# A change to a kernel

A Trainium2 kernel in raw Bass. Each change is traced through the code before it is run; then its result is given, and at the end why.

## The inputs

From the reference program:

~~~python
kernel_name = 'mk_gnn_ffn_d1_gnn_r32_94fe14'
~~~

The reference program's inputs, by name, type and shape:

~~~text
x: float32 [625, 512]
src: int32 [20000]
dst: int32 [20000]
L0_gnn_W: float32 [512, 512]
L0_gnn_b_w: float32 [512]
L0_gnn_a: float32 [1024]
L0_gnn_b_a: float32 []
L0_ffn_Wr: float32 [512, 8]
L0_ffn_br: float32 [8]
L0_ffn_W1: float32 [8, 512, 512]
L0_ffn_b1: float32 [8, 512]
L0_ffn_W2: float32 [8, 512, 512]
L0_ffn_b2: float32 [8, 512]
~~~

## The kernel

This version passes the check below. Parts that the changes do not touch are left out, as marked.

~~~python
from contextlib import ExitStack
import concourse.bass as bass
from concourse import mybir
F32 = mybir.dt.float32
BF16 = mybir.dt.bfloat16
I32 = mybir.dt.int32
U32 = mybir.dt.uint32
ALU = mybir.AluOpType
ACT = mybir.ActivationFunctionType
AX_X = mybir.AxisListType.X
N = 625
D = 512
E = 20000
NE = 8
NB = 5
BP = N // NB
KB = D // 128
EPS = 1e-5
SLOPE = 0.2
MAX_W = 3e38
MIN_DEN = 1e-38
CH = 128
NCH = -(-E // CH)
TAIL = E - (NCH - 1) * CH
STEP = N * CH // E
WIN = 24
BEFORE = 10
GN = 100
GC = GN // STEP
NG = -(-N // GN)
NP = NG * GN
GW = GN * NB
WC = WIN * NB
BAT = 5
NBAT = -(-NCH // BAT)
RB = 16
RING = RB * BAT
OHW = CH + WC
CAP = 128
ROUNDS = -(-N // CAP)
ROW = D + 5
GATE, TOK, MEAN, VAR, RSTD = D, D + 1, D + 2, D + 3, D + 4
HH = D // 2 + 1
FAR = 65536.0
BASE = 4096.0
NO_TOKEN = 1 << 20
WBUF = 4
def gnn_ffn(nc, x, src, dst, w_gnn, b_w, a, b_a, w_r, b_r, w1, b1, w2, b2, out):
    ctx = ExitStack()
    with ctx:
        def sb(name, shape, dt=F32):
            return ctx.enter_context(nc.sbuf_tensor(name, shape, dt))
        def sem(name):
            return ctx.enter_context(nc.semaphore(name))
        rows = sb("rows", [BP, NB, ROW])
        xn = sb("xn", [BP, NB, D])
        xnT = sb("xnT", [128, KB, N])
        hx = sb("hx", [BP, NB, D + 3])
        wexp_xsT = sb("wexp_xsT", [128, NB * NP])
        wexp = wexp_xsT[0:BP, :].rearrange("p (k n) -> p k n", k=NB)
        wt_fill = sb("wt_fill", [128, NB * NP])
        fill = wt_fill[:, 0:ROW]
        wt = wt_fill[0:BP, :].rearrange("p (k n) -> p k n", k=NB)
        e2_diag = sb("e2_diag", [BP, 2 * N])
        e2 = e2_diag[:, :].rearrange("p (s n) -> p s n", s=2)
        diag = e2_diag[:, 0:N].rearrange("p (k n) -> p k n", k=NB)
        wg = sb("wg", [128, KB, D + 2])
        a_bc = sb("a_bc", [128, 2, D])
        bw_bc = sb("bw_bc", [128, D + 2])
        ba_bc = sb("ba_bc", [128, 1])
# ... lines 71 to 84 left out
        edge_i = sb("edge_i", [128, 2, 2, CH], I32)
        edge_f = sb("edge_f", [128, 2, 2, CH])
        key_f = sb("key_f", [128, 2, 2, CH])
        hi_f = sb("hi_f", [128, 2, CH])
        keyT = sb("keyT", [128, 2, NCH])
# ... lines 90 to 98 left out
        ones_f = sb("ones_f", [128, 128])
        ones_b = sb("ones_b", [128, 128], BF16)
        zeros_b = sb("zeros_b", [128, 512], BF16)
        ident = sb("ident", [128, 128])
# ... lines 103 to 105 left out
        stats = sb("stats", [BP, 2, 6])
        mv = sb("mv", [BP, NB, 2])
        rstd1 = sb("rstd1", [BP, NB])
        vare = sb("vare", [BP, NB])
        minus_half = sb("minus_half", [BP, 1])
        junk = wexp_xsT[:, 0:D]
        s_low = sb("s_low", [BP, NB])
        minus_wr = sb("minus_wr", [BP, NE])
        den = sb("den", [BP, 2, 2])
        first_slot = sb("first_slot", [BP, NE])
        raw = sb("raw", [BP, NB, NE])
        lg = sb("lg", [BP, NB, NE])
        mx = sb("mx", [BP, NB])
# ... lines 119 to 128 left out
        slot_i = sb("slot_i", [BP, NB], I32)
        novr = sb("novr", [BP, 1])
        xs_dram = nc.dram_tensor("xs_dram", [NE * CAP, ROW], F32, kind="Internal").ap()
        pb = [ctx.enter_context(nc.psum_tensor(f"pb{i}", [128, 512], F32)) for i in range(8)]
        turn_bank = [pb[6], pb[7]]
        key_bank = pb[5]
        bad_sum = pb[4][0:1, 0:1]
        b1_ps = pb[4][:, 0:NE * KB]
        wr_ps = pb[4][0:BP, 64:64 + NE]
        h_bank = [(pb[0], pb[1]), (pb[2], pb[3])]
        sdst_bank = pb[6]
        sdst_last = pb[7][:, 0:BP]
        count_bank = [pb[4], pb[5], pb[0], pb[1], pb[2], pb[3], pb[4]]
# ... lines 142 to 146 left out
        xsT_bank = [pb[1], pb[2]]
        l1_bank = [(pb[3], pb[4]), (pb[5], pb[6])]
        l2_bank = [pb[7], pb[0]]
        x_loaded = [sem(f"x_loaded{b}") for b in range(NB)]
        edges_loaded = sem("edges_loaded")
        edges_padded = sem("edges_padded")
        wg_loaded = sem("wg_loaded")
        a_loaded = sem("a_loaded")
        small_loaded = sem("small_loaded")
        b2_loaded = sem("b2_loaded")
        w_loaded = [sem(f"w_loaded{e}") for e in range(NE)]
        fill_made = sem("fill_made")
        fill_stored = sem("fill_stored")
        pool_chain = sem("pool_chain")
        consts_made = sem("consts_made")
        dve_chain = sem("dve_chain")
        keys_made = sem("keys_made")
        keys_turned = sem("keys_turned")
        keys_copied = sem("keys_copied")
        bad_made = sem("bad_made")
        bad_summed = sem("bad_summed")
# ... lines 168 to 170 left out
        rstd_ready = sem("rstd_ready")
        xn_turned = sem("xn_turned")
        xnT_ready = sem("xnT_ready")
        sdst_done = sem("sdst_done")
        diag_ready = sem("diag_ready")
        s_low_ready = sem("s_low_ready")
        bw_ready = sem("bw_ready")
        wa_ready = sem("wa_ready")
        minus_wr_ready = sem("minus_wr_ready")
        wr_summed = sem("wr_summed")
        x2_ready = sem("x2_ready")
        shift_ready = sem("shift_ready")
        logits_done = sem("logits_done")
# ... lines 184 to 188 left out
        h_done = sem("h_done")
        h_copied = sem("h_copied")
# ... lines 191 to 223 left out
        out_written = sem("out_written")
        block = ctx.enter_context(nc.Block())
        def rows_of(t, b, w=D):
            return t[b * BP:(b + 1) * BP, 0:w]
        @block.sync
        def _(sp):
            sp.wait_ge(edges_padded, 2)
            ef = NCH - 1 - 128
            for s, t in enumerate((src, dst)):
                sp.dma_start(edge_i[:, s, 0, :], t[0:128 * CH].rearrange("(p c) -> p c", c=CH)).then_inc(edges_loaded, 16)
                sp.dma_start(edge_i[0:ef, s, 1, :],
                             t[128 * CH:(NCH - 1) * CH].rearrange("(p c) -> p c", c=CH)).then_inc(edges_loaded, 16)
                sp.dma_start(edge_i[ef:ef + 1, s, 1, 0:TAIL], t[(NCH - 1) * CH:E].unsqueeze(0)).then_inc(edges_loaded, 16)
            for b in range(NB):
                sp.dma_start(rows[:, b, 0:D], rows_of(x, b)).then_inc(x_loaded[b], 16)
            sp.dma_start(wg[:, :, 0:D], w_gnn.rearrange("(k p) n -> p k n", p=128)).then_inc(wg_loaded, 16)
            def load_weights(r, e):
                n = r * NE + e
                if not (isinstance(n, int) and n < WBUF):
                    sp.wait_ge(l2_done, n - WBUF + 1)
                sp.dma_start(w1_sb[:, e % WBUF, :, :],
                             w1[e].rearrange("(k p) f -> p k f", p=128)).then_inc(w_loaded[e], 16)
                sp.dma_start(w2_sb[:, e % WBUF, :, :],
                             w2[e].rearrange("(k p) f -> p k f", p=128)).then_inc(w_loaded[e], 16)
            def load_slots(r):
                sp.wait_ge(rows_scattered, (r + 1) * (16 * NB))
                for e in range(NE):
                    sp.dma_start(xs[:, e, :], xs_dram[e * CAP:(e + 1) * CAP, :]).then_inc(xs_loaded[e], 16)
            for e in range(WBUF):
                load_weights(0, e)
            sp.wait_ge(wt_done, NG)
            sp.dma_start(b2_bc, b2.partition_broadcast(128)).then_inc(b2_loaded, 16)
            load_slots(0)
            for e in range(WBUF, NE):
                load_weights(0, e)
            sp.wait_ge(over_flag, 1)
            more = sp.value_load(flags[0:1, 1:2])
            with sp.If(more != 0):
                with sp.Fori(1, ROUNDS) as r:
                    for e in range(WBUF):
                        load_weights(r, e)
                    sp.wait_ge(out_written, r * (16 * NE))
                    load_slots(r)
                    for e in range(WBUF, NE):
                        load_weights(r, e)
        @block.gpsimd
        def _(pool):
            chain = [0]
            def link(ins):
                chain[0] += 1
                ins.then_inc(pool_chain, 1)
                pool.wait_ge(pool_chain, chain[0])
            nc.gpsimd.memset(edge_i[:, 0, 1, :], -1).then_inc(edges_padded, 1)
            nc.gpsimd.memset(edge_i[:, 1, 1, :], N - 1).then_inc(edges_padded, 1)
            nc.gpsimd.memset(ones_f[:, :], 1.0)
            link(nc.gpsimd.memset(ident[:, :], 0.0))
            nc.gpsimd.affine_select(out=ident[:, :], in_=ident[:, :], compare_op=ALU.not_equal, fill=1.0,
                                    base=0, pattern=[[-1, 128]], channel_multiplier=1).then_inc(consts_made, 1)
            nc.gpsimd.iota(iota_b[:, :], pattern=[[1, CH]], base=0, channel_multiplier=0,
                           allow_small_or_imprecise_dtypes=True)
            nc.gpsimd.iota(shift[:, :], pattern=[[STEP * NB, NCH]], base=-BEFORE * NB, channel_multiplier=0,
                           allow_small_or_imprecise_dtypes=True).then_inc(consts_made, 1)
            def inv_std(b, which, var, to):
                pool.wait_ge(var_ready, which * NB + b + 1)
                link(nc.gpsimd.tensor_scalar(vare[:, b:b + 1], var, EPS, None, ALU.add))
                nc.gpsimd.tensor_tensor(to, vare[:, b:b + 1], minus_half[:, :], ALU.pow).then_inc(rstd_ready, 1)
            link(nc.gpsimd.memset(minus_half[:, :], -0.5))
            for b in range(NB):
                inv_std(b, 0, mv[:, b, 1:2], rstd1[:, b:b + 1])
            nc.gpsimd.memset(zeros_b[:, :], 0.0)
            nc.gpsimd.memset(ones_b[:, :], 1.0).then_inc(consts_made, 1)
            nc.gpsimd.memset(wexp[:, :, N:NP], 0.0)
            nc.gpsimd.memset(hx[:, :, D + 2:D + 3], 1.0).then_inc(consts_made, 1)
            nc.gpsimd.memset(fill[:, :], 0.0).then_inc(pool_chain, 1)
            chain[0] += 1
            pool.wait_ge(pool_chain, chain[0])
            nc.gpsimd.memset(fill[:, TOK:TOK + 1].bitcast(I32), NO_TOKEN).then_inc(fill_made, 1)
            nc.gpsimd.iota(rows[:, :, TOK:TOK + 1].bitcast(I32), pattern=[[BP, NB], [0, 1]], base=0, channel_multiplier=1)
            nc.gpsimd.iota(first_slot[:, :], pattern=[[CAP, NE]], base=-int(BASE), channel_multiplier=0,
# ... lines 303 to 335 left out
            scatter_out(0)
            pool.wait_ge(out_written, 16 * NE)
            pool.wait_ge(over_flag, 1)
            more = pool.value_load(flags[0:1, 1:2])
            with pool.If(more != 0):
                with pool.Fori(1, ROUNDS) as r:
                    for b in range(NB):
                        scatter_rows(r, b)
                    scatter_out(r)
                    pool.wait_ge(out_written, r * (16 * NE) + 16 * NE)
                nc.gpsimd.engine_nop()
        @block.scalar
        def _(act):
            act.dma_start(a_bc[:, :, :], a.rearrange("(t n) -> t n", t=2).partition_broadcast(128)).then_inc(a_loaded, 16)
            act.dma_start(bw_bc[:, 0:D], b_w.partition_broadcast(128)).then_inc(a_loaded, 16)
            act.dma_start(ba_bc[:, :], b_a.partition_broadcast(128)).then_inc(a_loaded, 16)
            act.dma_start(wr_sb[:, :, :], w_r.rearrange("(k p) n -> p k n", p=128)).then_inc(small_loaded, 16)
            act.dma_start(br_bc[:, :], b_r.partition_broadcast(BP)).then_inc(small_loaded, 16)
            act.dma_start(b1_row[:, :], b1.rearrange("e (k p) -> (e k) p", p=128)).then_inc(small_loaded, 16)
            act.wait_ge(keys_turned, 1)
            nc.scalar.copy(keyT[:, :, :], key_bank[:, 0:2 * NCH].rearrange("p (s c) -> p s c", s=2)).then_inc(keys_copied, 1)
            for b in range(NB):
                act.wait_ge(xn_turned, b + 1)
                nc.scalar.copy(xnT[:, :, b * BP:(b + 1) * BP],
                               turn_bank[b % 2][:, 0:KB * BP].rearrange("p (k n) -> p k n", k=KB)).then_inc(xnT_ready, 1)
            act.wait_ge(b1_turned, 1)
            nc.scalar.copy(b1T[:, :], b1_ps).then_inc(b1T_ready, 1)
            act.wait_ge(fill_made, 1)
            act.dma_start(xs_dram.rearrange("(e p) r -> p e r", p=CAP),
                          fill[:, :].unsqueeze(1).to_broadcast([128, NE, ROW])).then_inc(fill_stored, 16)
            for k in range(NB):
                act.wait_ge(h_done, k + 1)
                for t in range(2):
                    last = nc.scalar.copy(hx[:, k, t * HH:(t + 1) * HH], h_bank[k % 2][t][0:BP, 0:HH])
                last.then_inc(h_copied, 1)
            act.wait_ge(sdst_done, 1)
            n0 = 4 * BP
            for k in range(NB):
                act.wait_ge(s_low_ready, k + 1)
                nc.scalar.activation(wexp[:, k, 0:n0], sdst_bank[0:BP, 0:n0], ACT.Exp, bias=hx[:, k, D + 1:D + 2])
                nc.scalar.activation(wexp[:, k, n0:N], sdst_last[0:BP, :], ACT.Exp,
                                     bias=hx[:, k, D + 1:D + 2]).then_inc(exp_done, 1)
                if k >= 2:
                    act.wait_ge(wexp_ready, k - 1)
                nc.scalar.activation(e2[:, k % 2, 0:n0], sdst_bank[0:BP, 0:n0], ACT.Exp,
                                     bias=s_low[:, k:k + 1], scale=SLOPE)
                nc.scalar.activation(e2[:, k % 2, n0:N], sdst_last[0:BP, :], ACT.Exp,
                                     bias=s_low[:, k:k + 1], scale=SLOPE).then_inc(exp_done, 1)
            def copy_x2T(b):
                act.wait_ge(xn2_turned, b + 1)
                nc.scalar.copy(xnT[:, :, b * BP:(b + 1) * BP],
                               turn2_bank[b % 2][:, 0:KB * BP].rearrange("p (k n) -> p k n", k=KB)).then_inc(xn2T_ready, 1)
            def gate(b):
                act.wait_ge(shift_ready, b + 1)
                nc.scalar.activation(gate_e[:, b, :], shifted[:, b, :], ACT.Exp,
                                     accum_out=gsum[:, b:b + 1]).then_inc(gates_exp, 1)
            for b in range(NB):
                copy_x2T(b)
                gate(b)
            def round_act(r):
                for e in range(NE):
                    def n(back=0):
                        return r * NE + e + 1 - back
                    act.wait_ge(xs_turned, n())
                    if not (isinstance(r, int) and e < 2):
                        act.wait_ge(l1_done, n(2))
                    nc.scalar.copy(xsT[:, e % 2, :, :],
                                   xsT_bank[e % 2][:, :].rearrange("p (k n) -> p k n", k=KB)).then_inc(xsT_ready, 1)
                    if e >= 1:
                        relu(r, e - 1)
                relu(r, NE - 1)
            def relu(r, e):
                act.wait_ge(l1_half, r * NE + e + 1)
                if not (isinstance(r, int) and e < 2):
                    act.wait_ge(l2_done, r * NE + e - 1)
                for f in range(2):
                    last = nc.scalar.activation(h1T[:, e % 2, f, :], l1_bank[e % 2][0][:, f * CAP:(f + 1) * CAP], ACT.Relu,
                                                bias=b1T[:, e * KB + f:e * KB + f + 1])
                last.then_inc(relu_act, 1)
            round_act(0)
            act.wait_ge(over_flag, 1)
            more = act.value_load(flags[0:1, 1:2])
            with act.If(more != 0):
# ... lines 419 to 421 left out
        def _(dve):
            chain = [0]
            def link(ins):
                chain[0] += 1
                ins.then_inc(dve_chain, 1)
                dve.wait_ge(dve_chain, chain[0])
            dve.wait_ge(edges_loaded, 6 * 16)
            link(nc.vector.tensor_copy(edge_f[:, :, :, :], edge_i[:, :, :, :]))
            srcf, dstf = edge_f[:, 0, :, :], edge_f[:, 1, :, :]
            link(nc.vector.tensor_scalar(hi_f[:, :, :], srcf, float(BP), None, ALU.is_ge))
            for k in range(2, NB):
                link(nc.vector.scalar_tensor_tensor(hi_f[:, :, :], srcf, float(BP * k), hi_f[:, :, :], ALU.is_ge, ALU.add))
            nc.vector.scalar_tensor_tensor(key_f[:, 0, :, :], hi_f[:, :, :], -float(BP), srcf, ALU.mult, ALU.add)
            nc.vector.scalar_tensor_tensor(key_f[:, 1, :, :], dstf, float(NB), hi_f[:, :, :], ALU.mult,
                                           ALU.add).then_inc(keys_made, 1)
            def dot_a(row, t, to):
                link(nc.vector.tensor_tensor_reduce(out=junk[:, :], in0=row, in1=a_bc[:, t, :], scale=1.0, scalar=0.0,
                                                    op0=ALU.mult, op1=ALU.add, accum_out=to))
            def normalise_block(b):
                dve.wait_ge(rstd_ready, b + 1)
                nc.vector.tensor_scalar(xn[:, b, :], rows[:, b, 0:D], mv[:, b, 0:1], rstd1[:, b:b + 1], ALU.subtract,
                                        ALU.mult).then_inc(xn_ready, 1)
            for b in range(NB):
                dve.wait_ge(x_loaded[b], 16)
                link(nc.vector.bn_stats(stats[:, b % 2, :], rows[:, b, 0:D]))
                nc.vector.bn_aggr(mv[:, b, :], stats[:, b % 2, :]).then_inc(var_ready, 1)
                if b >= 1:
                    normalise_block(b - 1)
            normalise_block(NB - 1)
            dve.wait_ge(a_loaded, 48)
            for t in range(2):
                dot_a(bw_bc[:, 0:D], t, bw_bc[:, D + t:D + t + 1])
            nc.vector.tensor_tensor(bw_bc[:, D + 1:D + 2], bw_bc[:, D + 1:D + 2], ba_bc[:, :], ALU.add).then_inc(bw_ready, 1)
            dve.wait_ge(wg_loaded, 16)
            for k in range(KB):
                for t in range(2):
                    dot_a(wg[:, k, 0:D], t, wg[:, k, D + t:D + t + 1])
            dve.sem_inc(wa_ready, 1)
            dve.wait_ge(keys_copied, 1)
            dve.wait_ge(consts_made, 2)
            link(nc.vector.tensor_tensor(keyrel[:, :], keyT[:, 1, :], shift[:, :], ALU.subtract))
            for s, t in enumerate((keyT[:, 0, :], keyrel[:, :])):
                link(nc.vector.tensor_copy(key_d[:, s, :, :], t.unsqueeze(2).to_broadcast([128, NCH, 2])))
            def onehots(q):
                n = min(BAT, NCH - q * BAT)
                if q >= RB:
                    dve.wait_ge(onehots_free, q - RB + 1)
                to = ring[:, (q % RB) * BAT:(q % RB) * BAT + n, :]
                for s, c0, w in ((0, 0, CH), (1, CH, WC)):
                    shape = [128, n, w // 2, 2]
                    ins = nc.vector.tensor_tensor(
                        to[:, :, c0:c0 + w].rearrange("p c (w t) -> p c w t", t=2),
                        iota_b[:, 0:w].rearrange("p (w t) -> p w t", t=2).unsqueeze(1).to_broadcast(shape),
                        key_d[:, s, q * BAT:q * BAT + n, :].unsqueeze(2).to_broadcast(shape), ALU.is_equal)
                ins.then_inc(onehots_made, 1)
            def weigh(g, ready, ps, done):
                at = bass.ds(g * GN, GN)
                dve.wait_ge(*ready)
                nc.vector.scalar_tensor_tensor(wt[:, :, at], wexp[:, :, at], MAX_W,
                                               ps[0:BP, 0:GW].rearrange("p (n k) -> p k n", k=NB),
                                               ALU.min, ALU.mult).then_inc(done, 1)
            def weigh_band(g):
                weigh(g, (counts_done, g + 1), count_bank[g], wt_done)
            def whole_exp(k):
                dve.wait_ge(exp_done, 2 * (k + 1))
                nc.vector.tensor_tensor(wexp[:, k, 0:N], wexp[:, k, 0:N], e2[:, k % 2, :],
                                        ALU.max).then_inc(wexp_ready, 1)
            for q in range(RB):
                onehots(q)
                if q == 0:
                    link(nc.vector.tensor_scalar(clipped[:, :], keyrel[:, :], 0.0, float(WC - 1), ALU.max, ALU.min))
                    link(nc.vector.tensor_tensor(clipped[:, :], clipped[:, :], keyrel[:, :], ALU.not_equal))
                    nc.vector.tensor_reduce(bad[:, :], clipped[:, :], AX_X, ALU.add).then_inc(bad_made, 1)
                if q == RB - 1:
                    dve.wait_ge(bad_summed, 1)
                    dve.wait_ge(wr_summed, 1)
                    nc.vector.tensor_copy(flags[0:1, 0:1], bad_sum).then_inc(bad_flag, 1)
                    nc.vector.tensor_scalar(minus_wr[:, :], wr_ps, -1.0, None, ALU.mult).then_inc(minus_wr_ready, 1)
            for k in range(NB):
                dve.wait_ge(h_copied, k + 1)
                nc.vector.tensor_scalar(diag[:, k, :], ident[0:BP, 0:BP], hx[:, k, D:D + 1], None,
                                        ALU.mult).then_inc(diag_ready, 1)
            q = RB
            for k in range(NB):
                for _ in range(2):
                    onehots(q)
# ... lines 508 to 534 left out
            def add_gnn(b):
                pa, pc = agg_bank[b % 2]
                dve.wait_ge(agg_done, b + 1)
                link(nc.vector.tensor_scalar(den[:, b % 2, 0:1], pc[0:BP, HH:HH + 1], MIN_DEN, None, ALU.max))
                link(nc.vector.reciprocal(den[:, b % 2, 1:2], den[:, b % 2, 0:1]))
                nc.vector.scalar_tensor_tensor(rows[:, b, 0:HH], pa[0:BP, 0:HH], den[:, b % 2, 1:2], rows[:, b, 0:HH],
                                               ALU.mult, ALU.add)
                nc.vector.scalar_tensor_tensor(rows[:, b, HH:D], pc[0:BP, 0:D - HH], den[:, b % 2, 1:2],
                                               rows[:, b, HH:D], ALU.mult, ALU.add).then_inc(x2_ready, 1)
                dve.wait_ge(x2_ready, b + 1)
                link(nc.vector.bn_stats(stats[:, b % 2, :], rows[:, b, 0:D]))
                nc.vector.bn_aggr(rows[:, b, MEAN:MEAN + 2], stats[:, b % 2, :]).then_inc(var_ready, 1)
            def choose(b):
                dve.wait_ge(logits_done, b + 1)
                dve.wait_ge(var_ready, NB + b + 1)
                link(nc.vector.scalar_tensor_tensor(raw[:, b, :], minus_wr[:, :], rows[:, b, MEAN:MEAN + 1],
                                                    logit_bank[0:BP, b * NE:(b + 1) * NE], ALU.mult, ALU.add))
                dve.wait_ge(rstd_ready, NB + b + 1)
                link(nc.vector.scalar_tensor_tensor(lg[:, b, :], raw[:, b, :], rows[:, b, RSTD:RSTD + 1], br_bc[:, :],
                                                    ALU.mult, ALU.add))
                link(nc.vector.tensor_reduce(mx[:, b:b + 1], lg[:, b, :], AX_X, ALU.max))
                link(nc.vector.scalar_tensor_tensor(cand[:, b, :], lg[:, b, :], mx[:, b:b + 1], first_slot[:, :],
                                                    ALU.is_equal, ALU.mult))
                link(nc.vector.tensor_reduce(emin[:, b:b + 1], cand[:, b, :], AX_X, ALU.min))
                nc.vector.tensor_scalar(hot[:, b, :], cand[:, b, :], emin[:, b:b + 1], None,
                                        ALU.is_equal).then_inc(hot_ready, 1)
                nc.vector.tensor_scalar(shifted[:, b, :], lg[:, b, :], mx[:, b:b + 1], None,
                                        ALU.subtract).then_inc(shift_ready, 1)
            def find_slot(b):
                dve.wait_ge(gates_exp, b + 1)
                nc.vector.reciprocal(rows[:, b, GATE:GATE + 1], gsum[:, b:b + 1])
                dve.wait_ge(hot_ready, b + 1)
                dve.wait_ge(ranks_done, b + 1)
                link(nc.vector.tensor_tensor_reduce(out=prod[:, b, :], in0=rank_bank[0:BP, b * NE:(b + 1) * NE],
                                                    in1=hot[:, b, :], scale=1.0, scalar=BASE, op0=ALU.mult, op1=ALU.add,
                                                    accum_out=rank[:, b:b + 1]))
                link(nc.vector.tensor_scalar(over[:, b:b + 1], rank[:, b:b + 1], BASE + CAP, FAR, ALU.is_ge, ALU.mult))
                nc.vector.scalar_tensor_tensor(slot_i[:, b:b + 1], rank[:, b:b + 1], emin[:, b:b + 1], over[:, b:b + 1],
                                               ALU.add, ALU.add).then_inc(slots_ready, 1)
            dve.wait_ge(small_loaded, 48)
            dve.wait_ge(consts_made, 5)
            dve.wait_ge(minus_wr_ready, 1)
            for b in range(NB):
                add_gnn(b)
                if b >= 1:
                    choose(b - 1)
                    find_slot(b - 1)
            choose(NB - 1)
            find_slot(NB - 1)
            nc.vector.tensor_reduce(novr[:, :], over[:, :], AX_X, ALU.add).then_inc(over_made, 1)
            dve.wait_ge(over_summed, 1)
            nc.vector.tensor_copy(flags[0:1, 1:2], over_sum).then_inc(over_flag, 1)
            def round_dve(r, step):
                static = isinstance(r, int)
                def n(e):
                    return r * NE + e + 1
                def normalise(e):
                    dve.wait_ge(xs_loaded[e], r * 16 + 16)
                    if not (static and e < 2):
                        dve.wait_ge(xs_turned, n(e) - 2)
                    nc.vector.tensor_scalar(xs_n[:, e % 2, :], xs[:, e, 0:D], xs[:, e, MEAN:MEAN + 1],
                                            xs[:, e, RSTD:RSTD + 1], ALU.subtract, ALU.mult).then_inc(xs_n_ready, 1)
                    dve.wait_ge(xs_n_ready, n(e))
                    nc.vector.scalar_tensor_tensor(xs[:, e, 0:D], b2_bc[:, e, :], xs[:, e, GATE:GATE + 1],
                                                   xs[:, e, 0:D], ALU.mult, ALU.add).then_inc(step, 1)
                def relu(e):
                    dve.wait_ge(l1_done, n(e))
                    if not (static and e < 2):
                        dve.wait_ge(l2_done, n(e) - 2)
                    for f in range(2, KB):
                        last = nc.vector.tensor_scalar(h1T[:, e % 2, f, :], l1_bank[e % 2][1][:, (f - 2) * CAP:(f - 1) * CAP],
                                                       b1T[:, e * KB + f:e * KB + f + 1], 0.0, ALU.add, ALU.max)
                    last.then_inc(relu_dve, 1)
                def finish(e):
                    dve.wait_ge(l2_done, n(e))
                    dve.wait_ge(step, n(e))
                    nc.vector.scalar_tensor_tensor(xs[:, e, 0:D], l2_bank[e % 2][:, :], xs[:, e, GATE:GATE + 1],
                                                   xs[:, e, 0:D], ALU.mult, ALU.add).then_inc(y_ready, 1)
                normalise(0)
                normalise(1)
                for e in range(NE):
                    relu(e)
                    if e + 2 < NE:
                        normalise(e + 2)
                    if e >= 1:
                        finish(e - 1)
                finish(NE - 1)
# ... lines 622 to 627 left out
            with dve.If(more != 0):
                with dve.Fori(1, ROUNDS) as r:
                    dve.wait_ge(rows_scattered, r * (16 * NB))
                    nc.vector.tensor_scalar(rank[:, :], rank[:, :], -float(CAP), None, ALU.add).then_inc(round_chain, 1)
                    dve.wait_ge(round_chain, r * 4 - 3)
                    nc.vector.tensor_scalar(over[:, :], rank[:, :], BASE + CAP, FAR, ALU.is_ge, ALU.mult).then_inc(round_chain, 1)
                    nc.vector.scalar_tensor_tensor(under[:, :], rank[:, :], BASE, emin[:, :], ALU.is_lt,
                                                   ALU.mult).then_inc(round_chain, 1)
                    dve.wait_ge(round_chain, r * 4 - 1)
                    nc.vector.scalar_tensor_tensor(over[:, :], under[:, :], -FAR, over[:, :], ALU.mult,
                                                   ALU.add).then_inc(round_chain, 1)
                    dve.wait_ge(round_chain, r * 4)
                    nc.vector.tensor_tensor(over[:, :], over[:, :], emin[:, :], ALU.add).then_inc(slot_chain, 1)
                    dve.wait_ge(slot_chain, r)
                    nc.vector.tensor_tensor(slot_i[:, :], over[:, :], rank[:, :], ALU.add).then_inc(slots_ready, NB)
                    round_dve(r, b2_added)
        @block.tensor
        def _(pe):
            pe.wait_ge(consts_made, 1)
            pe.wait_ge(keys_made, 1)
            ef = NCH - 128
            for s in range(2):
                nc.tensor.transpose(key_bank[:, s * NCH:s * NCH + 128], key_f[:, s, 0, :], ident[:, :])
                last = nc.tensor.transpose(key_bank[:, s * NCH + 128:(s + 1) * NCH], key_f[0:ef, s, 1, :], ident[0:ef, 0:ef])
            last.then_inc(keys_turned, 1)
            for b in range(NB):
                pe.wait_ge(xn_ready, b + 1)
                if b >= 2:
                    pe.wait_ge(xnT_ready, b - 1)
                for k in range(KB):
                    last = nc.tensor.transpose(turn_bank[b % 2][:, k * BP:(k + 1) * BP], xn[:, b, k * 128:(k + 1) * 128],
                                               ident[0:BP, 0:BP])
                last.then_inc(xn_turned, 1)
            pe.wait_ge(small_loaded, 48)
            nc.tensor.transpose(b1_ps, b1_row[:, :], ident[0:NE * KB, 0:NE * KB]).then_inc(b1_turned, 1)
            def project(b):
                if b >= 2:
                    pe.wait_ge(h_copied, b - 1)
                for t in range(2):
                    to, at = h_bank[b % 2][t][0:BP, 0:HH], slice(t * HH, (t + 1) * HH)
                    nc.tensor.matmul(to, ones_f[0:1, 0:BP], bw_bc[0:1, at], start=True, stop=False)
                    for k in range(KB):
                        last = nc.tensor.matmul(to, xnT[:, k, b * BP:(b + 1) * BP], wg[:, k, at], start=False,
                                                stop=(k == KB - 1))
                last.then_inc(h_done, 1)
            pe.wait_ge(bw_ready, 1)
            pe.wait_ge(wa_ready, 1)
            for b in range(NB):
                pe.wait_ge(xnT_ready, b + 1)
                project(b)
            pe.wait_ge(b1T_ready, 1)
            pe.wait_ge(bad_made, 1)
            nc.tensor.matmul(bad_sum, bad[:, :], ones_f[:, 0:1], start=True, stop=True).then_inc(bad_summed, 1)
            for k in range(KB):
                last = nc.tensor.matmul(wr_ps, ones_f[:, 0:BP], wr_sb[:, k, :], start=(k == 0), stop=(k == KB - 1),
                                        skip_group_check=True)
            last.then_inc(wr_summed, 1)
            def opens_bank(g):
                if g < 2:
                    pe.wait_ge(bad_flag, 1)
                    pe.wait_ge(minus_wr_ready, 1)
                    pe.wait_ge(keys_copied, 1)
                elif g < NG - 1:
                    pe.wait_ge(h_copied, NB)
                else:
                    pe.wait_ge(wt_done, 1)
# ... lines 694 to 715 left out
            def repeat_sdst():
                for k in range(NB):
                    pe.wait_ge(diag_ready, k + 1)
                    to = sdst_bank[0:BP, k * BP:(k + 1) * BP] if k < 4 else sdst_last[0:BP, :]
                    last = nc.tensor.matmul(to, ones_f[0:BP, 0:BP], diag[:, k, :], start=True, stop=True)
                last.then_inc(sdst_done, 1)
# ... lines 722 to 740 left out
            def aggregate(b, k):
                if k == 0:
                    pe.wait_ge(wt_done, min(-(-BP * (b + 1) // GN), NG))
                    if b >= 2:
                        pe.wait_ge(x2_ready, b - 1)
                pa, pc = agg_bank[b % 2]
                lhs = wt[:, k, b * BP:(b + 1) * BP]
                nc.tensor.matmul(pa[0:BP, 0:HH], lhs, hx[:, k, 0:HH], start=(k == 0), stop=(k == NB - 1))
                last = nc.tensor.matmul(pc[0:BP, 0:HH + 1], lhs, hx[:, k, HH:2 * HH + 1], start=(k == 0), stop=(k == NB - 1))
                if k == NB - 1:
                    last.then_inc(agg_done, 1)
            def turn2(b):
                pe.wait_ge(x2_ready, b + 1)
                if b == 0:
                    pe.wait_ge(wt_done, NG)
                if b >= 2:
                    pe.wait_ge(xn2T_ready, b - 1)
                for k in range(KB):
                    last = nc.tensor.transpose(turn2_bank[b % 2][:, k * BP:(k + 1) * BP], rows[:, b, k * 128:(k + 1) * 128],
                                               ident[0:BP, 0:BP])
                last.then_inc(xn2_turned, 1)
            def route(b):
                pe.wait_ge(xn2T_ready, b + 1)
                if b >= 1:
                    pe.wait_ge(hot_ready, b)
                for k in range(KB):
                    last = nc.tensor.matmul(logit_bank[0:BP, b * NE:(b + 1) * NE], xnT[:, k, b * BP:(b + 1) * BP],
                                            wr_sb[:, k, :], start=(k == 0), stop=(k == KB - 1))
                last.then_inc(logits_done, 1)
            def order(b):
                pe.wait_ge(hot_ready, b + 1)
                if b >= 1:
                    pe.wait_ge(slots_ready, b)
                to = rank_bank[0:BP, b * NE:(b + 1) * NE]
                for t in range(b):
                    nc.tensor.matmul(to, ones_b[0:BP, 0:BP], hot[:, t, :], start=(t == 0), stop=False)
                nc.tensor.matmul(to, lower[:, :], hot[:, b, :], start=(b == 0), stop=True).then_inc(ranks_done, 1)
            pe.wait_ge(consts_made, 5)
            for b in range(NB):
                for k in range(NB):
                    if k == 1 and b >= 2:
                        order(b - 2)
                    if k == 3 and b >= 1:
                        turn2(b - 1)
                    aggregate(b, k)
                if b >= 1:
                    route(b - 1)
            turn2(NB - 1)
            order(NB - 2)
            route(NB - 1)
            order(NB - 1)
            pe.wait_ge(over_made, 1)
            nc.tensor.matmul(over_sum, novr[:, :], ones_f[0:BP, 0:1], start=True, stop=True).then_inc(over_summed, 1)
            def round_pe(r):
                static = isinstance(r, int)
                def n(e):
                    return r * NE + e + 1
                def turn(e):
                    pe.wait_ge(xs_n_ready, n(e))
                    if not (static and e < 2):
                        pe.wait_ge(xsT_ready, n(e) - 2)
                    for k in range(KB):
                        last = nc.tensor.transpose(xsT_bank[e % 2][:, k * CAP:(k + 1) * CAP],
                                                   xs_n[:, e % 2, k * 128:(k + 1) * 128], ident[:, :])
                    last.then_inc(xs_turned, 1)
                def layer1(e):
                    pe.wait_ge(xsT_ready, n(e))
# ... lines 808 to 843 left out
_INS = ['x', 'src', 'dst', 'L0_gnn_W', 'L0_gnn_b_w', 'L0_gnn_a', 'L0_gnn_b_a', 'L0_ffn_Wr', 'L0_ffn_br', 'L0_ffn_W1',
        'L0_ffn_b1', 'L0_ffn_W2', 'L0_ffn_b2']
def kernel(**inputs):
# ... lines 847 to 852 left out
    for name in _INS:
# ... lines 854 to 857 left out
        args.append(nc.dram_tensor(f"in_{name}_dram", a.shape, _mybir.dt.from_np(a.dtype), kind="ExternalInput").ap())
    args.append(nc.dram_tensor("out_0_dram", (N, D), _mybir.dt.float32, kind="ExternalOutput").ap())
# ... lines 860 to 863 left out
~~~

## The check

Each version is built for the chip and then run in the instruction-level simulator with its race detector on. The run must end, and the outputs must be finite and agree with the reference within bounds. A version can fail by a data race, a semaphore race, a deadlock, NaN or inf, wrong values, a read of memory that it has not written, or a refusal by the build. The simulator fills memory that was never written with NaN and refuses most reads of bytes that still belong to an earlier tile.

## Change 1, to the kernel above

~~~diff
--- before.py
+++ after.py
@@ -22,6 +22,7 @@
 CH = 128
 NCH = -(-E // CH)
 TAIL = E - (NCH - 1) * CH
+HC = (NCH - 1) // 2
 STEP = N * CH // E
 WIN = 24
 BEFORE = 10
@@ -60,6 +61,7 @@
         wexp = wexp_xsT[0:BP, :].rearrange("p (k n) -> p k n", k=NB)
         wt_fill = sb("wt_fill", [128, NB * NP])
         fill = wt_fill[:, 0:ROW]
+        a_row = wt_fill[0:1, ROW:ROW + 3 * D].rearrange("p (t n) -> p t n", t=3)
         wt = wt_fill[0:BP, :].rearrange("p (k n) -> p k n", k=NB)
         e2_diag = sb("e2_diag", [BP, 2 * N])
         e2 = e2_diag[:, :].rearrange("p (s n) -> p s n", s=2)
@@ -109,6 +111,7 @@
         vare = sb("vare", [BP, NB])
         minus_half = sb("minus_half", [BP, 1])
         junk = wexp_xsT[:, 0:D]
+        junk_p = wexp_xsT[:, D:3 * D].rearrange("p (t n) -> p t n", t=2)
         s_low = sb("s_low", [BP, NB])
         minus_wr = sb("minus_wr", [BP, NE])
         den = sb("den", [BP, 2, 2])
@@ -132,6 +135,7 @@
         pb = [ctx.enter_context(nc.psum_tensor(f"pb{i}", [128, 512], F32)) for i in range(8)]
         turn_bank = [pb[6], pb[7]]
         key_bank = pb[5]
+        spread_bank = [pb[0], pb[1], pb[2]]
         bad_sum = pb[4][0:1, 0:1]
         b1_ps = pb[4][:, 0:NE * KB]
         wr_ps = pb[4][0:BP, 64:64 + NE]
@@ -150,14 +154,16 @@
         x_loaded = [sem(f"x_loaded{b}") for b in range(NB)]
         edges_loaded = sem("edges_loaded")
         edges_padded = sem("edges_padded")
-        wg_loaded = sem("wg_loaded")
+        wg_loaded = [sem(f"wg_loaded{k}") for k in range(KB)]
         a_loaded = sem("a_loaded")
+        ba_loaded = sem("ba_loaded")
         small_loaded = sem("small_loaded")
         b2_loaded = sem("b2_loaded")
         w_loaded = [sem(f"w_loaded{e}") for e in range(NE)]
         fill_made = sem("fill_made")
         fill_stored = sem("fill_stored")
         pool_chain = sem("pool_chain")
+        ones_made = sem("ones_made")
         consts_made = sem("consts_made")
         dve_chain = sem("dve_chain")
         keys_made = sem("keys_made")
@@ -174,7 +180,9 @@
         sdst_done = sem("sdst_done")
         diag_ready = sem("diag_ready")
         s_low_ready = sem("s_low_ready")
-        bw_ready = sem("bw_ready")
+        spread_done = sem("spread_done")
+        spread_copied = sem("spread_copied")
+        wa_pool = sem("wa_pool")
         wa_ready = sem("wa_ready")
         minus_wr_ready = sem("minus_wr_ready")
         wr_summed = sem("wr_summed")
@@ -227,16 +235,10 @@
             return t[b * BP:(b + 1) * BP, 0:w]
         @block.sync
         def _(sp):
-            sp.wait_ge(edges_padded, 2)
-            ef = NCH - 1 - 128
-            for s, t in enumerate((src, dst)):
-                sp.dma_start(edge_i[:, s, 0, :], t[0:128 * CH].rearrange("(p c) -> p c", c=CH)).then_inc(edges_loaded, 16)
-                sp.dma_start(edge_i[0:ef, s, 1, :],
-                             t[128 * CH:(NCH - 1) * CH].rearrange("(p c) -> p c", c=CH)).then_inc(edges_loaded, 16)
-                sp.dma_start(edge_i[ef:ef + 1, s, 1, 0:TAIL], t[(NCH - 1) * CH:E].unsqueeze(0)).then_inc(edges_loaded, 16)
             for b in range(NB):
                 sp.dma_start(rows[:, b, 0:D], rows_of(x, b)).then_inc(x_loaded[b], 16)
-            sp.dma_start(wg[:, :, 0:D], w_gnn.rearrange("(k p) n -> p k n", p=128)).then_inc(wg_loaded, 16)
+            for k in range(KB):
+                sp.dma_start(wg[:, k, 0:D], w_gnn[k * 128:(k + 1) * 128, :]).then_inc(wg_loaded[k], 16)
             def load_weights(r, e):
                 n = r * NE + e
                 if not (isinstance(n, int) and n < WBUF):
@@ -273,9 +275,9 @@
                 chain[0] += 1
                 ins.then_inc(pool_chain, 1)
                 pool.wait_ge(pool_chain, chain[0])
-            nc.gpsimd.memset(edge_i[:, 0, 1, :], -1).then_inc(edges_padded, 1)
-            nc.gpsimd.memset(edge_i[:, 1, 1, :], N - 1).then_inc(edges_padded, 1)
-            nc.gpsimd.memset(ones_f[:, :], 1.0)
+            nc.gpsimd.memset(edge_i[:, 0, :, :], -1).then_inc(edges_padded, 1)
+            nc.gpsimd.memset(edge_i[:, 1, :, :], N - 1).then_inc(edges_padded, 1)
+            nc.gpsimd.memset(ones_f[:, :], 1.0).then_inc(ones_made, 1)
             link(nc.gpsimd.memset(ident[:, :], 0.0))
             nc.gpsimd.affine_select(out=ident[:, :], in_=ident[:, :], compare_op=ALU.not_equal, fill=1.0,
                                     base=0, pattern=[[-1, 128]], channel_multiplier=1).then_inc(consts_made, 1)
@@ -290,6 +292,10 @@
             link(nc.gpsimd.memset(minus_half[:, :], -0.5))
             for b in range(NB):
                 inv_std(b, 0, mv[:, b, 1:2], rstd1[:, b:b + 1])
+            pool.wait_ge(spread_copied, 1)
+            pool.wait_ge(wg_loaded[KB - 1], 16)
+            for t in range(2):
+                nc.gpsimd.tensor_tensor(junk_p[:, t, :], wg[:, KB - 1, 0:D], a_bc[:, t, :], ALU.mult).then_inc(wa_pool, 1)
             nc.gpsimd.memset(zeros_b[:, :], 0.0)
             nc.gpsimd.memset(ones_b[:, :], 1.0).then_inc(consts_made, 1)
             nc.gpsimd.memset(wexp[:, :, N:NP], 0.0)
@@ -346,28 +352,36 @@
                 nc.gpsimd.engine_nop()
         @block.scalar
         def _(act):
-            act.dma_start(a_bc[:, :, :], a.rearrange("(t n) -> t n", t=2).partition_broadcast(128)).then_inc(a_loaded, 16)
-            act.dma_start(bw_bc[:, 0:D], b_w.partition_broadcast(128)).then_inc(a_loaded, 16)
-            act.dma_start(ba_bc[:, :], b_a.partition_broadcast(128)).then_inc(a_loaded, 16)
+            act.dma_start(a_row[:, 0:2, :], a.rearrange("(o t n) -> o t n", o=1, t=2)).then_inc(a_loaded, 16)
+            act.dma_start(a_row[:, 2, :], b_w.unsqueeze(0)).then_inc(a_loaded, 16)
+            act.wait_ge(edges_padded, 2)
+            for s, t in enumerate((src, dst)):
+                act.dma_start(edge_i[0:HC, s, :, :],
+                              t[0:2 * HC * CH].rearrange("(h p c) -> p h c", p=HC, c=CH)).then_inc(edges_loaded, 16)
+                act.dma_start(edge_i[HC:HC + 1, s, 1, 0:TAIL], t[2 * HC * CH:E].unsqueeze(0)).then_inc(edges_loaded, 16)
+            act.dma_start(ba_bc[:, :], b_a.partition_broadcast(128)).then_inc(ba_loaded, 16)
             act.dma_start(wr_sb[:, :, :], w_r.rearrange("(k p) n -> p k n", p=128)).then_inc(small_loaded, 16)
             act.dma_start(br_bc[:, :], b_r.partition_broadcast(BP)).then_inc(small_loaded, 16)
             act.dma_start(b1_row[:, :], b1.rearrange("e (k p) -> (e k) p", p=128)).then_inc(small_loaded, 16)
-            act.wait_ge(keys_turned, 1)
-            nc.scalar.copy(keyT[:, :, :], key_bank[:, 0:2 * NCH].rearrange("p (s c) -> p s c", s=2)).then_inc(keys_copied, 1)
+            act.wait_ge(spread_done, 1)
+            for t in range(2):
+                nc.scalar.copy(a_bc[:, t, :], spread_bank[t][:, :])
+            nc.scalar.copy(bw_bc[:, 0:D], spread_bank[2][:, :]).then_inc(spread_copied, 1)
             for b in range(NB):
                 act.wait_ge(xn_turned, b + 1)
                 nc.scalar.copy(xnT[:, :, b * BP:(b + 1) * BP],
                                turn_bank[b % 2][:, 0:KB * BP].rearrange("p (k n) -> p k n", k=KB)).then_inc(xnT_ready, 1)
+            for t in range(2):
+                act.wait_ge(wa_pool, t + 1)
+                nc.scalar.activation(junk_p[:, t, :], junk_p[:, t, :], ACT.Copy,
+                                     accum_out=wg[:, KB - 1, D + t:D + t + 1]).then_inc(wa_ready, 1)
+            act.wait_ge(keys_turned, 1)
+            nc.scalar.copy(keyT[:, :, :], key_bank[:, 0:2 * NCH].rearrange("p (s c) -> p s c", s=2)).then_inc(keys_copied, 1)
             act.wait_ge(b1_turned, 1)
             nc.scalar.copy(b1T[:, :], b1_ps).then_inc(b1T_ready, 1)
             act.wait_ge(fill_made, 1)
             act.dma_start(xs_dram.rearrange("(e p) r -> p e r", p=CAP),
                           fill[:, :].unsqueeze(1).to_broadcast([128, NE, ROW])).then_inc(fill_stored, 16)
-            for k in range(NB):
-                act.wait_ge(h_done, k + 1)
-                for t in range(2):
-                    last = nc.scalar.copy(hx[:, k, t * HH:(t + 1) * HH], h_bank[k % 2][t][0:BP, 0:HH])
-                last.then_inc(h_copied, 1)
             act.wait_ge(sdst_done, 1)
             n0 = 4 * BP
             for k in range(NB):
@@ -389,8 +403,10 @@
                 act.wait_ge(shift_ready, b + 1)
                 nc.scalar.activation(gate_e[:, b, :], shifted[:, b, :], ACT.Exp,
                                      accum_out=gsum[:, b:b + 1]).then_inc(gates_exp, 1)
-            for b in range(NB):
-                copy_x2T(b)
+            copy_x2T(0)
+            for b in range(NB):
+                if b + 1 < NB:
+                    copy_x2T(b + 1)
                 gate(b)
             def round_act(r):
                 for e in range(NE):
@@ -425,15 +441,17 @@
                 chain[0] += 1
                 ins.then_inc(dve_chain, 1)
                 dve.wait_ge(dve_chain, chain[0])
-            dve.wait_ge(edges_loaded, 6 * 16)
-            link(nc.vector.tensor_copy(edge_f[:, :, :, :], edge_i[:, :, :, :]))
-            srcf, dstf = edge_f[:, 0, :, :], edge_f[:, 1, :, :]
-            link(nc.vector.tensor_scalar(hi_f[:, :, :], srcf, float(BP), None, ALU.is_ge))
-            for k in range(2, NB):
-                link(nc.vector.scalar_tensor_tensor(hi_f[:, :, :], srcf, float(BP * k), hi_f[:, :, :], ALU.is_ge, ALU.add))
-            nc.vector.scalar_tensor_tensor(key_f[:, 0, :, :], hi_f[:, :, :], -float(BP), srcf, ALU.mult, ALU.add)
-            nc.vector.scalar_tensor_tensor(key_f[:, 1, :, :], dstf, float(NB), hi_f[:, :, :], ALU.mult,
-                                           ALU.add).then_inc(keys_made, 1)
+            def make_keys():
+                live = slice(0, HC + 1)
+                dve.wait_ge(edges_loaded, 4 * 16)
+                link(nc.vector.tensor_copy(edge_f[live, :, :, :], edge_i[live, :, :, :]))
+                srcf, dstf, hi = edge_f[live, 0, :, :], edge_f[live, 1, :, :], hi_f[live, :, :]
+                link(nc.vector.tensor_scalar(hi, srcf, float(BP), None, ALU.is_ge))
+                for k in range(2, NB):
+                    link(nc.vector.scalar_tensor_tensor(hi, srcf, float(BP * k), hi, ALU.is_ge, ALU.add))
+                nc.vector.scalar_tensor_tensor(key_f[live, 0, :, :], hi, -float(BP), srcf, ALU.mult, ALU.add)
+                nc.vector.scalar_tensor_tensor(key_f[live, 1, :, :], dstf, float(NB), hi, ALU.mult,
+                                               ALU.add).then_inc(keys_made, 1)
             def dot_a(row, t, to):
                 link(nc.vector.tensor_tensor_reduce(out=junk[:, :], in0=row, in1=a_bc[:, t, :], scale=1.0, scalar=0.0,
                                                     op0=ALU.mult, op1=ALU.add, accum_out=to))
@@ -448,15 +466,17 @@
                 if b >= 1:
                     normalise_block(b - 1)
             normalise_block(NB - 1)
-            dve.wait_ge(a_loaded, 48)
-            for t in range(2):
-                dot_a(bw_bc[:, 0:D], t, bw_bc[:, D + t:D + t + 1])
-            nc.vector.tensor_tensor(bw_bc[:, D + 1:D + 2], bw_bc[:, D + 1:D + 2], ba_bc[:, :], ALU.add).then_inc(bw_ready, 1)
-            dve.wait_ge(wg_loaded, 16)
-            for k in range(KB):
+            dve.wait_ge(spread_copied, 1)
+            for k in range(KB - 1):
+                dve.wait_ge(wg_loaded[k], 16)
                 for t in range(2):
                     dot_a(wg[:, k, 0:D], t, wg[:, k, D + t:D + t + 1])
             dve.sem_inc(wa_ready, 1)
+            make_keys()
+            for t in range(2):
+                dot_a(bw_bc[:, 0:D], t, bw_bc[:, D + t:D + t + 1])
+            dve.wait_ge(ba_loaded, 16)
+            link(nc.vector.tensor_tensor(bw_bc[:, D + 1:D + 2], bw_bc[:, D + 1:D + 2], ba_bc[:, :], ALU.add))
             dve.wait_ge(keys_copied, 1)
             dve.wait_ge(consts_made, 2)
             link(nc.vector.tensor_tensor(keyrel[:, :], keyT[:, 1, :], shift[:, :], ALU.subtract))
@@ -486,8 +506,17 @@
                 dve.wait_ge(exp_done, 2 * (k + 1))
                 nc.vector.tensor_tensor(wexp[:, k, 0:N], wexp[:, k, 0:N], e2[:, k % 2, :],
                                         ALU.max).then_inc(wexp_ready, 1)
+            def keep_h(k):
+                dve.wait_ge(h_done, k + 1)
+                for t in range(2):
+                    at = slice(t * HH, (t + 1) * HH)
+                    last = nc.vector.tensor_tensor(hx[:, k, at], h_bank[k % 2][t][0:BP, 0:HH], bw_bc[0:BP, at], ALU.add)
+                last.then_inc(h_copied, 1)
+            KEEP = {2: 0, 7: 1, 12: 2}
             for q in range(RB):
                 onehots(q)
+                if q in KEEP:
+                    keep_h(KEEP[q])
                 if q == 0:
                     link(nc.vector.tensor_scalar(clipped[:, :], keyrel[:, :], 0.0, float(WC - 1), ALU.max, ALU.min))
                     link(nc.vector.tensor_tensor(clipped[:, :], clipped[:, :], keyrel[:, :], ALU.not_equal))
@@ -498,6 +527,8 @@
                     nc.vector.tensor_copy(flags[0:1, 0:1], bad_sum).then_inc(bad_flag, 1)
                     nc.vector.tensor_scalar(minus_wr[:, :], wr_ps, -1.0, None, ALU.mult).then_inc(minus_wr_ready, 1)
             for k in range(NB):
+                if k >= 3:
+                    keep_h(k)
                 dve.wait_ge(h_copied, k + 1)
                 nc.vector.tensor_scalar(diag[:, k, :], ident[0:BP, 0:BP], hx[:, k, D:D + 1], None,
                                         ALU.mult).then_inc(diag_ready, 1)
@@ -577,9 +608,8 @@
             for b in range(NB):
                 add_gnn(b)
                 if b >= 1:
-                    choose(b - 1)
                     find_slot(b - 1)
-            choose(NB - 1)
+                choose(b)
             find_slot(NB - 1)
             nc.vector.tensor_reduce(novr[:, :], over[:, :], AX_X, ALU.add).then_inc(over_made, 1)
             dve.wait_ge(over_summed, 1)
@@ -643,13 +673,12 @@
                     round_dve(r, b2_added)
         @block.tensor
         def _(pe):
+            pe.wait_ge(ones_made, 1)
+            pe.wait_ge(a_loaded, 32)
+            for t in range(3):
+                last = nc.tensor.matmul(spread_bank[t][:, :], ones_f[0:1, :], a_row[:, t, :], start=True, stop=True)
+            last.then_inc(spread_done, 1)
             pe.wait_ge(consts_made, 1)
-            pe.wait_ge(keys_made, 1)
-            ef = NCH - 128
-            for s in range(2):
-                nc.tensor.transpose(key_bank[:, s * NCH:s * NCH + 128], key_f[:, s, 0, :], ident[:, :])
-                last = nc.tensor.transpose(key_bank[:, s * NCH + 128:(s + 1) * NCH], key_f[0:ef, s, 1, :], ident[0:ef, 0:ef])
-            last.then_inc(keys_turned, 1)
             for b in range(NB):
                 pe.wait_ge(xn_ready, b + 1)
                 if b >= 2:
@@ -665,16 +694,22 @@
                     pe.wait_ge(h_copied, b - 1)
                 for t in range(2):
                     to, at = h_bank[b % 2][t][0:BP, 0:HH], slice(t * HH, (t + 1) * HH)
-                    nc.tensor.matmul(to, ones_f[0:1, 0:BP], bw_bc[0:1, at], start=True, stop=False)
                     for k in range(KB):
-                        last = nc.tensor.matmul(to, xnT[:, k, b * BP:(b + 1) * BP], wg[:, k, at], start=False,
+                        last = nc.tensor.matmul(to, xnT[:, k, b * BP:(b + 1) * BP], wg[:, k, at], start=(k == 0),
                                                 stop=(k == KB - 1))
                 last.then_inc(h_done, 1)
-            pe.wait_ge(bw_ready, 1)
-            pe.wait_ge(wa_ready, 1)
+            pe.wait_ge(spread_copied, 1)
+            pe.wait_ge(wa_ready, 3)
             for b in range(NB):
                 pe.wait_ge(xnT_ready, b + 1)
                 project(b)
+                if b == 0:
+                    pe.wait_ge(keys_made, 1)
+                    for s in range(2):
+                        for h in range(2):
+                            last = nc.tensor.transpose(key_bank[:, s * NCH + h * HC:s * NCH + h * HC + HC + h],
+                                                       key_f[0:HC + h, s, h, :], ident[0:HC + h, 0:HC + h])
+                    last.then_inc(keys_turned, 1)
             pe.wait_ge(b1T_ready, 1)
             pe.wait_ge(bad_made, 1)
             nc.tensor.matmul(bad_sum, bad[:, :], ones_f[:, 0:1], start=True, stop=True).then_inc(bad_summed, 1)
@@ -778,15 +813,15 @@
             pe.wait_ge(consts_made, 5)
             for b in range(NB):
                 for k in range(NB):
-                    if k == 1 and b >= 2:
+                    if b >= 1 and k == 2:
+                        turn2(b - 1)
+                    if b >= 1 and k == 4:
+                        route(b - 1)
+                    if b >= 2 and k == 1:
                         order(b - 2)
-                    if k == 3 and b >= 1:
-                        turn2(b - 1)
                     aggregate(b, k)
-                if b >= 1:
-                    route(b - 1)
+            order(NB - 2)
             turn2(NB - 1)
-            order(NB - 2)
             route(NB - 1)
             order(NB - 1)
             pe.wait_ge(over_made, 1)
~~~

### Trace

1. Hunks in order.
- `HC = 78` (NCH = 157, TAIL = 32).
- `a_row`: partition 0 of `wt_fill`, columns 517..2052. `junk_p`: `wexp_xsT` columns 512..1535, all 128 partitions. `spread_bank` = pb0..pb2.
- Semaphores: `wg_loaded[k]`, `ba_loaded`, `ones_made`, `spread_done`, `spread_copied`, `wa_pool` added; `bw_ready` removed.
- SP: edge loads removed; `wg` loaded per k.
- Pool: wider `edge_i` memsets; products into `junk_p`.
- ACT: `a_row` and edge loads, spread copies, accumulating Copy, `keyT` copy later, `hx` copies removed, `copy_x2T` one ahead.
- DVE: `make_keys` later, bias dots later, `keep_h`, `choose(b)` earlier.
- PE: spread matmuls, bias matmul removed, key transposes after `project(0)`, tail reordered.

2. Edge layout. `2*HC*CH` = 19968 = E − 32. Chunk h·78+p lands at partition p, half h; the tail at partition 78, half 1. Four DMAs give 64, matching `4 * 16`. Transposes: h=0 writes columns 0..77 from 78 partitions, h=1 columns 78..156 from 79; column equals chunk index. `live` covers 79 partitions, all padded by the memsets, and `act.wait_ge(edges_padded, 2)` precedes the loads. The matmul `bad_sum` reads `bad` over key positions within a chunk, unchanged at 128.

3. Spread. PE waits `ones_made` and `a_loaded` 32 (two DMAs), writes 128×512 fp32 per bank, one bank each. ACT copies after `spread_done`. Is pb0..pb2 reused early? `pe.wait_ge(spread_copied, 1)` stands before `project(0)`; the increment rides the last of three in-order ACT copies. `a_row` is overwritten by `weigh` into `wt` on DVE, which has passed `spread_copied`. `fill` is columns 0..516, disjoint from `a_row`.

4. Early waits. Pool `inv_std` ×5 needs `var_ready` only, then `spread_copied` needs ACT, which needs `edges_padded` and `spread_done`; both come first on their engines. `consts_made` 1 and 2 precede the new pool wait. `wa_ready`: one from DVE, two from ACT; PE waits for 3, the total, so a single set of increments meets it. `dot_a` links each reduce before `sem_inc`. `project(0)` reading `wg[:, 3]` from DMA is ordered through `wg_loaded[3]` → pool → `wa_pool` → ACT → `wa_ready`.

5. Middle waits. PE: `project(0)`, `keys_made`, `keys_turned`, `project(1)`. ACT copies `keyT`, then `b1T` (`b1_turned` issued before `project`). DVE passes `keys_copied`, `onehots(0)`, `bad_made`, `keep_h(0)` at q=2 (`h_done` 1, `h_copied` 1) → `project(2)`; `keep_h(1)` at q=7 → `project(3)`; `keep_h(2)` at q=12 (`h_done` 3) → `project(4)` needs `h_copied` 3, met. PE then issues `bad_summed` and `wr_summed`, which DVE awaits at q=15. `keep_h(3)`, `keep_h(4)` find `h_done` 4, 5. `q < RB` needs no `onehots_free`. No cycle forms here. `keep_h` has one PSUM input; it reads `bw_bc` columns 0..513, written by ACT (`spread_copied`) and linked DVE ops. `hx` column 514 of the pool memset is outside 0..513.

6. `junk_p` against the pool memset. `nc.gpsimd.memset(wexp[:, :, N:NP], 0.0)`: NG = 7, NP = 700, so it writes columns k·700+625..k·700+699 on partitions 0..124: 625..699, 1325..1399, 2025..2099 and on. `junk_p[:, 0]` is 512..1023 and contains 625..699; `junk_p[:, 1]` is 1024..1535 and contains 1325..1399. The old `junk` (0..511) stayed clear of these.

7. What orders the memset? On pool the sequence is two `tensor_tensor(junk_p...)`, `memset(zeros_b)`, `memset(ones_b)`, then the `wexp` memset, with no `wait_ge` among them. ACT's `activation(junk_p[:, t, :], junk_p[:, t, :], ACT.Copy, accum_out=...)` waits `wa_pool` t+1 and reads and rewrites those columns. Pool never waits on `wa_ready` or any ACT semaphore between the products and the memset; its last ACT-derived wait is `spread_copied`, raised before the Copy. ACT's waits up to the Copy are `spread_done`, `xn_turned`, `wa_pool`; none follows the memset, which is signalled first through the later `consts_made` 4. The Trainium skill, "Trainium Architecture — The Big Picture", states that engines run in parallel and order only through semaphores. The memset write and the ACT read/write of the same bytes are therefore unordered on every schedule.

8. Consequences for values. Memset before the Copy zeroes 75 of 512 products, corrupting `wg[:, 3, D+t]`. Memset after it leaves correct sums and zero padding. Either order is a conflicting pair without a happens-before edge, which the detector meets during the run, before outputs are compared. The pool products against the pool memset are also a same-engine write-after-write with no wait.

9. Later `wexp` writes by ACT Exp follow the Copy on the same engine, behind `sdst_done`, which descends from `wa_ready` 3 through PE; that pair is ordered.

10. Tail, PE order: agg(0); b=1: agg k0,k1, `turn2(0)`, k2,k3, `route(0)`, k4 (`agg_done` 2); b=2: k0, `order(0)`, k1, `turn2(1)`, `route(1)`. DVE: `add_gnn(0)`, `choose(0)`, `add_gnn(1)`, `find_slot(0)`, `choose(1)`. `choose(0)` needs `route(0)`, issued before `agg_done` 2, needing `xn2T_ready` 1 from `copy_x2T(0)`. ACT then waits `xn2_turned` 2 before `gate(0)`. `turn2(1)` needs `x2_ready` 2 from `add_gnn(1)`, which precedes `find_slot(0)`; `order(0)` needs only `hot_ready` 1. So `gate(0)` runs and `find_slot(0)` completes. `route(1)` needs `xn2T_ready` 2 and `hot_ready` 1, met. b=3: `order(1)` needs `hot_ready` 2, `slots_ready` 1, met.

11. Last trips. After the loop `order(3)` needs `hot_ready` 4 (`route(3)` issued at b=4, k=4) and `slots_ready` 3; `find_slot(2)` needs `gate(2)`, after `copy_x2T(3)`, from `turn2(3)` at b=4, k=2. `turn2(4)` needs `add_gnn(4)`, which precedes `find_slot(3)`; `gate(3)` follows `copy_x2T(4)`. The chain resolves. Logit bank: `route(b)` waits `hot_ready` b, after the read in `choose(b-1)`. Rank bank: `order(b)` waits `slots_ready` b. The definitions of `agg_bank`, `turn2_bank`, `logit_bank`, `rank_bank` and the pool's second `inv_std` loop are left out and are not judged.

12. Legality. Pool `tensor_tensor` has SBUF operands only; no SBUF tensor is added. Whether the builder accepts `ACT.Copy` with `accum_out`, the Trainium skill does not say beyond ACTIVATE having an accumulator output.

13. Weighing. No wait cycle or semaphore ambiguity appears in the printed lines. The overlap of `junk_p` with the `wexp[:, :, N:NP]` memset is unordered on every schedule and occurs early, ahead of any output. The forecast is a data race in `wexp_xsT` between pool and ACT.

Verdict before the run: it fails with a data race (chance of passing: 5 in 100).

### Result

The version failed with a data race.

~~~text
RaceCondition: Single-core race (core 0)
WRITE(wexp_xsT) without proper synchronization with prior op WRITE(wexp_xsT) which is Pool instruction #24, but this WRITE is only synchronized with Pool instructions through #22.
Prior Instruction I-197 :  PL TensorTensor wait:S[wg_loaded3]>=16 out=[dt.float32@wexp_xsT_set+512:[[3500, 128], [1, 512]]] in=[dt.float32@wg_set+1542:[[2056, 128], [1, 512]], dt.float32@a_bc_set:[[1024, 128], [1, 512]]] op=AluOpType.mult  update:S[wa_pool]++1
Current Instruction I-201 :  PL Memset out=[dt.float32@wexp_xsT_set+625:[[3500, 125], [700, 5], [1, 75]]] mode=Const constant=0 
~~~

## Trying a fix

Steps 6 to 8 found it. I-197 (Pool #24) is the first product, columns 512..1023; I-201 is the `wexp` memset, synchronized only through #22. The repair must put both products and both ACT copies before that memset; waiting for the full `wa_ready` count of 3 does so.

~~~diff
--- before.py
+++ after.py
@@ -299,4 +299,5 @@
             nc.gpsimd.memset(zeros_b[:, :], 0.0)
             nc.gpsimd.memset(ones_b[:, :], 1.0).then_inc(consts_made, 1)
+            pool.wait_ge(wa_ready, 3)
             nc.gpsimd.memset(wexp[:, :, N:NP], 0.0)
             nc.gpsimd.memset(hx[:, :, D + 2:D + 3], 1.0).then_inc(consts_made, 1)
~~~

Each ACT copy waits for its product and then raises `wa_ready`, so the full count of 3 orders products and copies before the memset. The printed producers of that count need only `consts_made` 1 and the first five `rstd_ready`, both issued earlier by Pool, so no cycle appears. The main risk is a second fault in the reordered tail, whose bank definitions and Pool loop are not printed. Chance of passing: 77 in 100.

The patched version passed the check.

The run confirms that the wait closes the reported pair; the patched version was not run on a chip. It cures the fault at the cost of overlap: Pool's later memsets now follow both ACT copies and the `dot_a` loop on DVE. Two phrases are wrong. "must put": disjoint columns would also do. "need only": `ones_made` 1, `edges_padded` 2 and `wa_pool` 2 are also needed, all raised earlier by Pool.

## Why change 1 failed

The message gives the rule: a later Pool write needs synchronization with an earlier Pool write of the same bytes; program order does not count. Before the change, `junk` ended at column 511, below the padding.

A chip would be exposed too. For the reported pair alone, both Pool outputs start at partition 0, so one core serves the same partitions and it is likely benign. The memset against ACT's Copy is the harmful pair.

The trace in hindsight. Step 6 decided it, and the closing sentence of step 8 names the pair that the detector reported. Steps 7 and 13 put the memset against ACT's Copy first. That pair is real in the code, but the run stopped at the Pool pair, so "between pool and ACT" in step 13's forecast is false.

Step 7's list of ACT's waits omits `act.wait_ge(edges_padded, 2)`; that semaphore is raised before the memset, so the conclusion stands. Step 12's doubt closes: the build accepted `ACT.Copy` with `accum_out`. Steps 10 and 11 left the bank definitions and the second `inv_std` loop unjudged; the patched version keeps that tail and passed. In the patched version the memset and ACT's Copy still share bytes, now in a fixed order.

To carry over. When a new scratch view is cut from a tensor that already carries another view, compute its column range against every access of the other view, padding memsets included. Then check that semaphore waits or explicit drains, directly or through a chain, order each overlapping pair in SBUF that includes a compute instruction and of which at least one is a write, also when both are Pool instructions.
